# A change to a kernel

A Trainium2 kernel in raw Bass. Each change is traced through the code before it is run; then its result is given, and at the end why.

## The inputs

From the reference program:

~~~python
kernel_name = 'mk_gnn_ffn_d2_gnn_r16_7dde6c'
~~~

The reference program's inputs, by name, type and shape:

~~~text
x: float32 [3125, 256]
src: int32 [103125]
dst: int32 [103125]
edge_attr_8: float32 [103125, 8]
L0_gnn_W: float32 [256, 256]
L0_gnn_a_left: float32 [8, 32]
L0_gnn_a_right: float32 [8, 32]
L0_ffn_gate_w: float32 [256, 16]
L0_ffn_gate_b: float32 [16]
L0_ffn_w1: float32 [16, 256, 512]
L0_ffn_w2: float32 [16, 256, 512]
L0_ffn_w3: float32 [16, 512, 256]
L1_gnn_W1: float32 [256, 256]
L1_gnn_as1: float32 [256]
L1_gnn_ad1: float32 [256]
L1_gnn_b1: float32 [256]
L1_gnn_W2: float32 [256, 256]
L1_gnn_as2: float32 [256]
L1_gnn_ad2: float32 [256]
L1_gnn_b2: float32 [256]
L1_gnn_W3: float32 [256, 256]
L1_gnn_as3: float32 [256]
L1_gnn_ad3: float32 [256]
L1_gnn_b3: float32 [256]
L1_ffn_attention_mask: float32 [8, 1, 1, 256]
L1_ffn_wr: float32 [256, 1]
L1_ffn_br: float32 [1]
L1_ffn_w1: float32 [256, 1024]
L1_ffn_b1: float32 [1024]
L1_ffn_w2: float32 [1024, 256]
L1_ffn_b2: float32 [256]
~~~

## The kernel

This version passes the check below. Parts that the changes do not touch are left out, as marked.

~~~python
import numpy as np
import concourse.bass as bass
from concourse import mybir
from contextlib import ExitStack
F32 = mybir.dt.float32
BF16 = mybir.dt.bfloat16
I32 = mybir.dt.int32
ALU = mybir.AluOpType
ACT = mybir.ActivationFunctionType
AX = mybir.AxisListType
P = 128
N = 3125
D = 256
E = 103125
HEADS, CH = 8, 32
NB = -(-N // P)
# ... lines 17 to 19 left out
NS = SA * SC
# ... lines 21 to 30 left out
SLOPE = 0.2
PAD = 4000.0
BIG = 1024.0
NEG = -1.0e30
WQ, WPQ = 2, WIN // 2
def new_semaphore(nc, g, name):
    s = nc.alloc_semaphore(name)
    g["semaphores"][-1].append(s)
    return s
# ... lines 40 to 47 left out
    def __init__(self, eng, sem, base=0):
        self.eng, self.sem, self.base, self.n = eng, sem, base, 0
# ... lines 50 to 53 left out
    def wait(self):
        self.eng.wait_ge(self.sem, self.base + self.n)
# ... lines 56 to 58 left out
        sb = lambda n, s, d=F32: ctx.enter_context(nc.sbuf_tensor(n, s, d))
        sem = lambda n: new_semaphore(nc, g, n)
# ... lines 61 to 78 left out
        rows = sb("rows", [1, 4, WIN])
        zero = sb("zero_row", [1, WIN])
        psT = [ctx.enter_context(nc.psum_tensor(f"psT{i}", [P, 512], F32)) for i in range(2)]
        s_pad, s_in, s_ci, s_f, s_T, s_Tc, s_mm, s_mmd, s_mmb, s_v, s_w, s_wd, s_wr = (
            sem(n) for n in ("s_pad", "s_in", "s_ci", "s_f", "s_T", "s_Tc", "s_mm", "s_mmd", "s_mmb", "s_v",
                             "s_w", "s_wd", "s_wr"))
        full = (E // P) // P * P
        rest = E // P - full
        tail = E - (E // P) * P
        block = ctx.enter_context(nc.Block())
# ... lines 89 to 141 left out
                    nc.tensor.transpose(psT[n % 2][:, 0:r], ef[0:r, k, q, :], g["ident"][0:r, 0:r]).then_inc(s_T, 1)
# ... lines 143 to 215 left out
        sb = lambda n, s, d=F32: ctx.enter_context(nc.sbuf_tensor(n, s, d))
        sem = lambda n: new_semaphore(nc, g, n)
# ... lines 218 to 235 left out
        s_k, s_c, s_st, s_oh, s_used, s_xst, s_xoh, s_xused, s_log, s_mask = (
            sem(n) for n in ("s_k", "s_c", "s_stage", "s_onehots", "s_used", "s_xstage", "s_xonehots", "s_xused",
                             "s_log", "s_mask"))
        s_out = [sem(f"s_out{i}") for i in range(ROWS)]
        block = ctx.enter_context(nc.Block())
# ... lines 241 to 327 left out
        def _(pool):
            nc.gpsimd.iota(first[:, :], [[-P, WIN]], base=0, channel_multiplier=0,
                           allow_small_or_imprecise_dtypes=True).then_inc(s_c, 1)
# ... lines 331 to 369 left out
FULL = N // P
# ... lines 371 to 387 left out
PART = 5
NPART = NB // PART
EXTRA = N - FULL * P
assert NPART * PART == NB and EXTRA > 0
@phase
def node_phase(nc, g, name, xt, x_in=None, y=None, y_in=None, x_out=None, unit=False, xn_out=None, xn_store=None,
               gelu=False, layernorm=True, add_loops=False):
    with ExitStack() as ctx:
        sb = lambda n, s, d=F32: ctx.enter_context(nc.sbuf_tensor(f"{name}_{n}", s, d))
        sem = lambda n: new_semaphore(nc, g, f"{name}_{n}")
        ps = [ctx.enter_context(nc.psum_tensor(f"{name}_ps{i}", [P, 512], F32)) for i in range(4)]
        s_gelu, s_pad, s_sum, s_c, s_mv, s_sq, s_n, s_T, s_xt, s_out = (
            sem(n) for n in ("s_gelu", "s_pad", "s_sum", "s_c", "s_mv", "s_sq", "s_n", "s_T", "s_xt", "s_out"))
        s_in = [sem(f"s_in{i}") for i in range(NPART)]
# ... lines 402 to 404 left out
            xn = xn_out if xn_out is not None else sb("xn", [P, NB, D])
            st = sb("st", [P, NB, 6])
            mv = sb("mv", [P, NB, 2])
            rs = sb("rs", [P, 4, NB])
# ... lines 409 to 415 left out
        block = ctx.enter_context(nc.Block())
        sums = NPART if y is not None else 0
        if add_loops:
            @block.gpsimd
            def _(pool):
                pool.wait_ge(s_lexp, 1)
                nc.gpsimd.tensor_scalar(lv[:, 2, :], lv[:, 1, :], 1.0, None, ALU.add).then_inc(s_lone, 1)
                pool.wait_ge(s_lln, 1)
                nc.gpsimd.tensor_scalar(lv[:, 3, :], lv[:, 2, :], -1.0, None, ALU.mult).then_inc(s_lneg, 1)
# ... lines 425 to 468 left out
            def step(ins):
                c(ins)
                c.wait()
# ... lines 472 to 541 left out
def project_phase(nc, g, name, xt, hx, w, a_l, a_r, heads, w_is_out_in):
    R = D + 2 * heads
    with ExitStack() as ctx:
        sb = lambda n, s, d=F32: ctx.enter_context(nc.sbuf_tensor(f"{name}_{n}", s, d))
        sem = lambda n: new_semaphore(nc, g, f"{name}_{n}")
        wn = sb("wn", [P, 2, D])
        wT = sb("wT", [P, 2, D])
        A = sb("A", [P, 2, 2 * heads])
        wx = sb("wx", [P, 2, R])
# ... lines 551 to 556 left out
        s_le, s_z, s_a, s_w, s_T, s_Tc, s_A, s_wx, s_h, s_hc, s_l, s_lc, s_st = (
            sem(n) for n in ("s_le", "s_z", "s_a", "s_w", "s_T", "s_Tc", "s_A", "s_wx", "s_h", "s_hc", "s_l", "s_lc", "s_st"))
        block = ctx.enter_context(nc.Block())
# ... lines 560 to 580 left out
        def _(pe):
# ... lines 582 to 584 left out
                    last = nc.tensor.transpose(ps[k][:, m * P:(m + 1) * P], wn[:, m, k * P:(k + 1) * P], g["ident"][:, :])
# ... lines 586 to 594 left out
            for b in range(NB):
# ... lines 596 to 600 left out
                last.then_inc(s_h, 1)
            pe.wait_ge(s_le, 1)
            for j in range(NL):
                nc.tensor.transpose(psl[j % 2][0:LR, 0:P], le[:, j * LR:(j + 1) * LR], g["ident"][:, :]).then_inc(s_l, 1)
        @block.vector
        def _(dve):
            nc.vector.memset(A[:, :, :], 0.0).then_inc(s_z, 1)
            for k in range(2):
                dve.wait_ge(s_T, k + 1)
                nc.vector.tensor_copy(wT[:, k, :], ps[k][:, 0:D]).then_inc(s_Tc, 1)
            dve.wait_ge(s_Tc, 2)
            for k in range(2):
# ... lines 613 to 615 left out
                nc.vector.tensor_copy(wx[:, k, 0:D], io[:, k, :]).then_inc(s_wx, 1)
            for b in range(NB):
                dve.wait_ge(s_h, b + 1)
                nc.vector.tensor_copy(hx[:, b, :], ps[b % 4][:, 0:R]).then_inc(s_hc, 1)
        @block.scalar
        def _(act):
            act.wait_ge(s_hc, NB)
            nc.scalar.activation(le[:, :].rearrange("p (h b) -> p h b", b=NB),
                                 hx[:, :, D + heads:R].rearrange("p b h -> p h b"), ACT.Copy).then_inc(s_le, 1)
            for j in range(NL):
                act.wait_ge(s_l, j + 1)
                nc.scalar.activation(lr[:, 0, j, :], psl[j % 2][0:LR, 0:P], ACT.Copy)
                nc.scalar.activation(lr[:, 1, j, :], psl[j % 2][0:LR, 0:P], ACT.Copy, scale=SLOPE).then_inc(s_lc, 1)
TG = [7, 6, 6, 6]
# ... lines 630 to 865 stand in the diff
def heads_phase(nc, g, hx, y_dram):
    with ExitStack() as ctx:
        sb = lambda n, s, d=F32: ctx.enter_context(nc.sbuf_tensor(f"hd_{n}", s, d))
        sem = lambda n: new_semaphore(nc, g, f"hd_{n}")
        el = sb("el", [P, HG, 2, NS])
        sc = sb("scores", [P, 3, NS])
        mask = sb("mask", [P, 2, NS])
        pT = sb("probsT", [P, 2, 7 * P])
        nm = sb("negmax", [P, 3])
        den = sb("den", [P, 3, HG, 2])
        rden = sb("rden", [P, 3, HG])
        spare = sb("spare", [1, 1])
        oT = sb("sumsT", [P, HG, P])
        fold = sb("fold", [P, CH])
        y = sb("y_stage", [P, 3, P])
        psT = [ctx.enter_context(nc.psum_tensor(f"hd_psT{i}", [P, 1024], F32)) for i in range(2)]
        psO = [ctx.enter_context(nc.psum_tensor(f"hd_psO{i}", [P, 512], F32)) for i in range(3)]
        psY = ctx.enter_context(nc.psum_tensor("hd_psY", [P, 512], F32))
        names = ("s_leaky", "s_nm", "s_exp", "s_turned", "s_copied", "s_products", "s_sum", "s_rden", "s_y", "s_oT", "s_yT",
                 "s_slope", "s_fold")
        s_lk, s_nm, s_ex, s_T, s_ev, s_mm, s_sum, s_rd, s_y, s_oT, s_yT, s_sl, s_fold = (sem(n) for n in names)
        s_mask = [sem(f"s_mask{i}") for i in range(2)]
        s_store = [sem(f"s_store{i}") for i in range(3)]
        s_el = [sem(f"s_el{h}") for h in range(HG)]
        block = ctx.enter_context(nc.Block())
        BLOCKS = PASSES * NB
        UNITS = BLOCKS * HG
        CG = P // CH
        halves = (slice(0, CUT), slice(CUT, NS))
        def load_el(eng, q, h, i):
            rows = (g["el_dram"], g["el_slope_dram"])[i]
            eng.dma_start(el[:, h, i, :], rows[q * HG + h:q * HG + h + 1, 0:NS].broadcast_to([P, NS])).then_inc(s_el[h], 16)
# ... lines 898 to 911 left out
        def _(pool):
            for B in range(BLOCKS):
                q, b = B // NB, B % NB
                pool.wait_ge(s_y, B + 1)
                nc.gpsimd.dma_start(y_dram[b * P:(b + 1) * P, q * P:(q + 1) * P], y[:, B % 3, :]).then_inc(s_store[B % 3], 16)
            for i in range(3):
                pool.wait_ge(s_store[i], 16 * len(range(i, BLOCKS, 3)))
        @block.scalar
        def _(act):
            def exps(u, j):
                B, k = u // HG, u % HG
                if j == 0:
                    act.wait_ge(s_nm, u + 1)
                    if k == 0 and B >= 3:
                        act.wait_ge(s_y, B - 2)
                nc.scalar.activation(sc[:, u % 3, halves[j]], sc[:, u % 3, halves[j]], ACT.Exp, scale=-1.0,
                                     bias=nm[:, u % 3:u % 3 + 1], accum_out=den[:, B % 3, k, j:j + 1]).then_inc(s_ex, 1)
            def copy_out(u, gi):
                n = u * 4 + gi
                act.wait_ge(s_T, n + 1)
                if n >= 2:
                    act.wait_ge(s_mm, n - 1)
                w = TG[gi] * P
                nc.scalar.activation(pT[:, gi % 2, 0:w], psT[gi % 2][:, 0:w], ACT.Copy).then_inc(s_ev, 1)
            def slope_el(h):
                act.wait_ge(s_el[h], 16)
                nc.scalar.activation(el[:, h, 1, :], el[:, h, 0, :], ACT.Copy, scale=SLOPE).then_inc(s_sl, 1)
# ... lines 939 to 952 left out
            nc.vector.tensor_reduce(fold[:, :], g["ident"][:, :].rearrange("p (j c) -> p c j", c=CH), AX.X,
                                    ALU.add).then_inc(s_fold, 1)
# ... lines 955 to 974 left out
            def sums(B):
                i = B % 3
                dve.wait_ge(s_ex, (B + 1) * HG * 2)
                nc.vector.tensor_tensor(rden[:, i, :], den[:, i, :, 0], den[:, i, :, 1], ALU.add).then_inc(s_sum, 1)
                dve.wait_ge(s_sum, B + 1)
                nc.vector.reciprocal(rden[:, i, :], rden[:, i, :]).then_inc(s_rd, 1)
                dve.wait_ge(s_mm, (B + 1) * HG * 4)
                nc.vector.tensor_copy(oT[:, :, :].rearrange("p h n -> p (h n)"), psO[i][:, 0:HG * P]).then_inc(s_oT, 1)
# ... lines 983 to 1004 left out
        def _(pe):
            pe.wait_ge(s_fold, 1)
            def transposes(n):
# ... lines 1008 to 1012 left out
                for t in range(TG[gi]):
                    c0 = (T0[gi] + t) * P
                    r = min(P, NS - c0)
                    last = nc.tensor.transpose(psT[gi % 2][0:r, t * P:(t + 1) * P], sc[:, u % 3, c0:c0 + r], g["ident"][:, :])
                last.then_inc(s_T, 1)
            def products(n):
                u, gi = n // 4, n % 4
                B, h = u // HG, u % HG
                pe.wait_ge(s_ev, n + 1)
                if gi == 0 and h == 0 and B >= 3:
                    pe.wait_ge(s_y, B - 2)
                c0 = (B // NB * HG + h) * CH
                for t in range(TG[gi]):
                    tt = T0[gi] + t
                    r = min(P, NS - tt * P)
                    cg = tt % CG
                    last = nc.tensor.matmul(psO[B % 3][cg * CH:(cg + 1) * CH, h * P:(h + 1) * P], hx[0:r, tt, c0:c0 + CH],
                                            pT[0:r, gi % 2, t * P:(t + 1) * P], start=tt < CG, stop=tt >= sum(TG) - CG)
                last.then_inc(s_mm, 1)
            def transpose_sums(B):
                pe.wait_ge(s_oT, B + 1)
                for h in range(HG):
                    last = nc.tensor.matmul(psY[:, h * CH:(h + 1) * CH], oT[:, h, :], fold[:, :], start=True, stop=True)
                last.then_inc(s_yT, 1)
            transposes(0)
            for n in range(UNITS * 4):
                if n + 1 < UNITS * 4:
                    transposes(n + 1)
                products(n)
# ... lines 1042 to 1047 stand in the diff
HALF = CT * P // 2
assert NCH * CT == NB and HALF <= 512
HB = HID // P
NT = (2 * N + XE * (P - 1)) // P
assert NT % 2 == 0
NPAIR = NT // 2
@phase
def router_phase(nc, g, xt, tok, wgt, tile_e, spare, a):
    with ExitStack() as ctx:
        sb = lambda n, s, d=F32: ctx.enter_context(nc.sbuf_tensor(f"rt_{n}", s, d))
        sem = lambda n: new_semaphore(nc, g, f"rt_{n}")
# ... lines 1059 to 1061 left out
        pr = sb("probs", [P, NB, XE])
# ... lines 1063 to 1072 left out
        before = sb("before", [P, P])
        floor = sb("tile_floor", [P, XE, NB])
        full = sb("tile_used", [P, XE, NB])
# ... lines 1076 to 1099 left out
        s_in, s_io, s_l, s_c, s_z, s_e, s_one, s_hot, s_rank, s_zero, s_clear, s_sel, s_inv = (
            sem(n) for n in ("s_in", "s_io", "s_l", "s_c", "s_z", "s_e", "s_one", "s_hot", "s_rank", "s_zero", "s_clear",
                             "s_selectors", "s_inverse"))
        block = ctx.enter_context(nc.Block())
        rows = lambda b: P if b < FULL else EXTRA
# ... lines 1105 to 1159 left out
        def _(act):
            act.wait_ge(s_z, 1)
            nc.scalar.activation(lg[:, :, :], lg[:, :, :], ACT.Exp).then_inc(s_e, 1)
# ... lines 1163 to 1167 left out
            def step(ins):
                c(ins)
                c.wait()
# ... lines 1171 to 1242 left out
def moe_phase(nc, g, tile_e, tok, wgt, xn_rows, x_rows, a):
    with ExitStack() as ctx:
        sb = lambda n, s, d=F32: ctx.enter_context(nc.sbuf_tensor(f"moe_{n}", s, d))
        sem = lambda n: new_semaphore(nc, g, f"moe_{n}")
# ... lines 1247 to 1249 left out
        xT = sb("xT", [P, 2, 2, P])
# ... lines 1251 to 1255 left out
        psT = ctx.enter_context(nc.psum_tensor("moe_ps_hT", [P, 512], F32))
        psx = ctx.enter_context(nc.psum_tensor("moe_ps_xT", [P, 512], F32))
        pso = [ctx.enter_context(nc.psum_tensor(f"moe_o{i}", [P, 512], F32)) for i in range(2)]
        s_w = [sem(f"s_w{i}") for i in range(4)]
        s_x = [sem(f"s_x{i}") for i in range(2)]
        s_st = sem("s_added")
        s_ready, s_xt, s_xc, s_h1, s_h2, s_sil, s_hid, s_ht, s_hc, s_o, s_y = (
            sem(n) for n in ("s_weights", "s_x_transposed", "s_x_copied", "s_h1", "s_h2", "s_silu", "s_hidden",
                             "s_h_transposed", "s_h_copied", "s_out", "s_y"))
        block = ctx.enter_context(nc.Block())
        ident = g["ident"]
# ... lines 1267 to 1317 left out
            def transpose_x(t, s):
                pe.wait_ge(s_x[s], t * 8 + (16 - 8 * s))
                for k in range(2):
                    last = nc.tensor.transpose(psx[:, k * P:(k + 1) * P], x[:, s, k * P:(k + 1) * P], ident[:, :])
                last.then_inc(s_xt, 1)
            def products(out, s, e, i, done):
                for k in range(2):
                    last = nc.tensor.matmul(out[:, :], xT[:, s, k, :], line(w12[:, bass.ds(e, 1), i, k, :]),
                                            start=k == 0, stop=k == 1)
                last.then_inc(done, 1)
# ... lines 1328 to 1368 left out
            def copy_h(t):
                act.wait_ge(s_ht, t + 1)
                if not first(t, 1):
                    act.wait_ge(s_o, t)
                nc.scalar.activation(hT[:, :, :].rearrange("p m n -> p (m n)"), psT[:, :], ACT.Copy).then_inc(s_hc, 1)
            def step(t, s):
                act.wait_ge(s_h1, t + 1)
                if not first(t, 2):
                    act.wait_ge(s_ht, t - 1)
                nc.scalar.activation(hid[:, s, :], ps1[:, :], ACT.Silu).then_inc(s_sil, 1)
                if not first(t, 1):
                    copy_h(t - 1)
# ... lines 1381 to 1384 left out
            def copy_x(t, s):
                dve.wait_ge(s_xt, t + 1)
                nc.vector.tensor_copy(xT[:, s, :, :].rearrange("p k n -> p (k n)"), psx[:, 0:2 * P]).then_inc(s_xc, 1)
# ... lines 1388 to 1392 left out
            def step(t, s):
                dve.wait_ge(s_sil, t + 1)
                dve.wait_ge(s_h2, t + 1)
                nc.vector.tensor_tensor(hid[:, s, :], hid[:, s, :], ps2[:, :], ALU.mult).then_inc(s_hid, 1)
                if not final(t, 1):
                    copy_x(t + 1, 1 - s)
                if not first(t, 1):
                    copy_y(t - 1, 1 - s)
# ... lines 1401 to 1408 left out
def mod_phase(nc, g, xt, xn, ff, a, x3, out):
    with ExitStack() as ctx:
        sb = lambda n, s, d=F32: ctx.enter_context(nc.sbuf_tensor(f"mod_{n}", s, d))
        sem = lambda n: new_semaphore(nc, g, f"mod_{n}")
# ... lines 1413 to 1433 left out
        (s_wr, s_in, s_k, s_w, s_wt, s_wd, s_row, s_res, s_sum, s_h, s_hid, s_o, s_ff, s_c, s_y1, s_y2, s_st) = (
            sem(n) for n in names)
        block = ctx.enter_context(nc.Block())
# ... lines 1437 to 1565 left out
def program(nc, a, out):
    g = {"semaphores": []}
    with ExitStack() as ctx:
        sb = lambda n, s, d=F32: ctx.enter_context(nc.sbuf_tensor(n, s, d))
        dram = lambda n, s: nc.dram_tensor(n, s, F32).ap()
# ... lines 1571 to 1577 left out
        x1 = dram("x1", [NP + P, D])
        xn1 = dram("xn1_dram", [NP + P, D])
        x3 = dram("x3", [N, D])
        g["ident"] = sb("ident", [P, P])
# ... lines 1582 to 1589 left out
        y_dram = dram("y_dram", [NP, D])
        with ExitStack() as s:
            hx = s.enter_context(nc.sbuf_tensor("hx0", [P, NB, D + 2 * HEADS], F32))
            with ExitStack() as s2:
                xt = s2.enter_context(nc.sbuf_tensor("xt0", [P, 2, NP], F32))
                node_phase(nc, g, "n0", xt, x_in=a["x"], add_loops=True)
                project_phase(nc, g, "p0", xt, hx, a["L0_gnn_W"], a["L0_gnn_a_left"], a["L0_gnn_a_right"], HEADS, True)
            heads_phase(nc, g, hx, y_dram)
        tok = sb("slot_token", [P, NT], I32)
        wgt = sb("slot_gate", [P, NT])
        tile_e = sb("tile_expert", [1, NT], I32)
        with ExitStack() as s:
            xt = s.enter_context(nc.sbuf_tensor("xt1", [P, 2, NP], F32))
            with nc.sbuf_tensor("y1", [P, NB, D], F32) as y:
# ... lines 1604 to 1618 stand in the diff
_INS = ["x", "src", "dst", "L0_gnn_W", "L0_gnn_a_left", "L0_gnn_a_right", "L0_ffn_gate_w", "L0_ffn_gate_b", "L0_ffn_w1",
        "L0_ffn_w2", "L0_ffn_w3", "L1_gnn_W1", "L1_gnn_as1", "L1_gnn_ad1", "L1_gnn_b1", "L1_gnn_W2", "L1_gnn_as2",
        "L1_gnn_ad2", "L1_gnn_b2", "L1_gnn_W3", "L1_gnn_as3", "L1_gnn_ad3", "L1_gnn_b3", "L1_ffn_wr", "L1_ffn_br",
        "L1_ffn_w1", "L1_ffn_b1", "L1_ffn_w2", "L1_ffn_b2"]
def kernel(**inputs):
# ... lines 1624 to 1635 left out
~~~

## The check

Each version is built for the chip and then run in the instruction-level simulator with its race detector on. The run must end, and the outputs must be finite and agree with the reference within bounds. A version can fail by a data race, a semaphore race, a deadlock, NaN or inf, wrong values, a read of memory that it has not written, or a refusal by the build. The simulator fills memory that was never written with NaN and refuses most reads of bytes that still belong to an earlier tile.

## Change 1, to the kernel above

~~~diff
--- before.py
+++ after.py
@@ -630,236 +630,6 @@
 T0 = [sum(TG[:i]) for i in range(4)]
 CUT = T0[2] * P
 assert sum(TG) * P >= NS > (sum(TG) - 1) * P
-@phase
-def attention_phase(nc, g, name, hx, y, heads, h0, H, body, bias=None, y_dram=None):
-    HC = D // heads
-    W = H * HC
-    CG = P // HC if H > 1 else 1
-    assert H == 1 or W == P
-    MS = 2 if H > 1 else 3
-    assert body % 3 == 0 and body % MS == 0
-    with ExitStack() as ctx:
-        sb = lambda n, s, d=F32: ctx.enter_context(nc.sbuf_tensor(f"{name}_{n}", s, d))
-        sem = lambda n: new_semaphore(nc, g, f"{name}_{n}")
-        el = sb("el", [P, H, 2, NS])
-        sc = sb("scores", [P, 3, NS])
-        mask = sb("mask", [P, MS, NS])
-        pT = sb("probsT", [P, 2, 7 * P])
-        nm = sb("negmax", [P, 3])
-        den = sb("den", [P, 3, H, 2])
-        rden = sb("rden", [P, 3, H])
-        spare = sb("spare", [1, 1])
-        bb = sb("bias", [P, D]) if bias is not None else None
-        has = sb("has_edge", [P, NB]) if bias is not None else None
-        psT = [ctx.enter_context(nc.psum_tensor(f"{name}_psT{i}", [P, 1024], F32)) for i in range(2)]
-        psO = [ctx.enter_context(nc.psum_tensor(f"{name}_psO{i}", [P, 512], F32)) for i in range(3)]
-        if H > 1:
-            oT = sb("sumsT", [P, H, P])
-            fold = sb("fold", [P, HC])
-            psY = ctx.enter_context(nc.psum_tensor(f"{name}_psY", [P, 512], F32))
-        s_oT, s_yT, s_sl, s_fold = sem("s_oT"), sem("s_yT"), sem("s_slope_el"), sem("s_fold")
-        names = ("s_leaky", "s_nm", "s_ex", "s_T", "s_ev", "s_mm", "s_sum", "s_rd", "s_has",
-                 "s_y", "s_bias")
-        s_lk, s_nm, s_ex, s_T, s_ev, s_mm, s_sum, s_rd, s_has, s_y, s_bias = (
-            sem(n) for n in names)
-        s_mask = [sem(f"s_mask{i}") for i in range(body)]
-        s_store, s_free = sem("s_store"), sem("s_free")
-        s_el = [sem(f"s_el{h}") for h in range(H)]
-        block = ctx.enter_context(nc.Block())
-        LOOP = (NB - (1 if H > 1 else 2)) // body
-        T_CREDIT, EV_CREDIT, MM_CREDIT, Y_CREDIT, NM_CREDIT = 12, 2, 2, 3, MS * H
-        halves = (slice(0, CUT), slice(CUT, NS))
-        def bodies(eng, emit):
-            with eng.Fori(0, LOOP) as i:
-                emit(i * body, body, False)
-            emit(LOOP * body, NB - LOOP * body, True)
-        def col(t, b, c):
-            return t[:, bass.ds(b, 1), c:c + 1].rearrange("p o c -> p (o c)")
-        def load_el(eng, h):
-            eng.dma_start(el[:, h, 0, :], g["el_dram"][h0 + h:h0 + h + 1, 0:NS].broadcast_to([P, NS])).then_inc(s_el[h], 16)
-        @block.sync
-        def _(sp):
-            load_el(sp, 0)
-            if bias is not None:
-                sp.dma_start(bb[:, :], bias.rearrange("(o n) -> o n", o=1).broadcast_to([P, D])).then_inc(s_bias, 16)
-            def emit(b, n, last):
-                for i in range(n):
-                    sp.wait_ge(s_nm, (b + i) * H + H)
-                    sp.dma_start(mask[:, i % MS, :],
-                                 g["mask_dram"][bass.ds((b + i) * P, P), :]).then_inc(s_mask[i % body], 16)
-            bodies(sp, emit)
-        if y_dram is not None:
-            @block.gpsimd
-            def _(pool):
-                pool.sem_inc(s_free, 3)
-                def emit(b, n, last):
-                    for i in range(n):
-                        pool.wait_ge(s_y, b + (i + 1 + Y_CREDIT))
-                        nc.gpsimd.dma_start(y_dram[bass.ds((b + i) * P, P), h0 * HC:h0 * HC + W], y[:, i % 3, :]).then_inc(s_store, 16)
-                        pool.wait_ge(s_store, (b + i) * 16 + 16)
-                        pool.sem_inc(s_free, 1)
-                bodies(pool, emit)
-        @block.scalar
-        def _(act):
-            def exps(b, k, j):
-                if j == 0:
-                    act.wait_ge(s_nm, b * H + (k + 1 + NM_CREDIT))
-                    if k % H == 0:
-                        act.wait_ge(s_y, b + (k // H + 1))
-                nc.scalar.activation(sc[:, k % 3, halves[j]], sc[:, k % 3, halves[j]], ACT.Exp, scale=-1.0,
-                                     bias=nm[:, k % 3:k % 3 + 1], accum_out=den[:, k // H % 3, k % H, j:j + 1]).then_inc(s_ex, 1)
-            def copy_out(b, k, gi):
-                n = (b * H + k) * 4 + gi
-                act.wait_ge(s_T, n + (T_CREDIT + 1))
-                act.wait_ge(s_mm, n + (MM_CREDIT - 1))
-                w = TG[gi] * P
-                nc.scalar.activation(pT[:, gi % 2, 0:w], psT[gi % 2][:, 0:w], ACT.Copy).then_inc(s_ev, 1)
-            def emit(b, n, last):
-                U = n * H
-                for k in range(U):
-                    for gi in range(4):
-                        copy_out(b, k, gi)
-                        if gi % 2 == 1 and (not last or k + 1 < U):
-                            exps(b, k + 1, gi // 2)
-            def slope_el(h):
-                act.wait_ge(s_el[h], 16)
-                nc.scalar.activation(el[:, h, 1, :], el[:, h, 0, :], ACT.Copy, scale=SLOPE).then_inc(s_sl, 1)
-            slope_el(0)
-            for h in range(1, H):
-                load_el(act, h)
-            exps(0, 0, 0)
-            exps(0, 0, 1)
-            for h in range(1, H):
-                slope_el(h)
-            bodies(act, emit)
-        @block.vector
-        def _(dve):
-            dve.sem_inc(s_y, Y_CREDIT)
-            dve.sem_inc(s_nm, NM_CREDIT)
-            if H > 1:
-                nc.vector.tensor_reduce(fold[:, :], g["ident"][:, :].rearrange("p (j c) -> p c j", c=HC), AX.X,
-                                        ALU.add).then_inc(s_fold, 1)
-            if bias is not None:
-                dve.wait_ge(s_bias, 16)
-            def maxima(b, k):
-                u = b * H + k
-                c = k % 3
-                if k % H == 0:
-                    i = k // H
-                    dve.wait_ge(s_mask[i % body], (b // body + i // body) * 16 + 16 if isinstance(b, int)
-                                else b // body * 16 + (i // body * 16 + 16))
-                if k < H:
-                    dve.wait_ge(s_sl, k + 1)
-                dve.wait_ge(s_T, u * 4 + (T_CREDIT - 8))
-                nc.vector.scalar_tensor_tensor(sc[:, c, :], el[:, k % H, 0, :], col(hx, b + k // H, D + h0 + k % H),
-                                               el[:, k % H, 1, :], ALU.subtract, ALU.min).then_inc(s_lk, 1)
-                dve.wait_ge(s_lk, u + 1)
-                nc.vector.memset(spare[:, :], 0.0)
-                nc.vector.tensor_tensor_reduce(out=sc[:, c, :], in0=sc[:, c, :], in1=mask[:, k // H % MS, :],
-                                               scale=1.0, scalar=3.0e38, op0=ALU.add, op1=ALU.min,
-                                               accum_out=nm[:, c:c + 1]).then_inc(s_nm, 1)
-                if bias is not None:
-                    dve.wait_ge(s_nm, u + (NM_CREDIT + 1))
-                    nc.vector.tensor_scalar(has[:, bass.ds(b + k, 1)], nm[:, c:c + 1], -NEG / 2, None, ALU.is_lt)
-            def sums(b, k):
-                blk = b + k // H
-                i = k // H % 3
-                dve.wait_ge(s_ex, (b * H + k) * 2 + 2)
-                nc.vector.tensor_tensor(rden[:, i, :], den[:, i, :, 0], den[:, i, :, 1], ALU.add).then_inc(s_sum, 1)
-                dve.wait_ge(s_sum, blk + 1)
-                nc.vector.reciprocal(rden[:, i, :], rden[:, i, :]).then_inc(s_rd, 1)
-                dve.wait_ge(s_rd, blk + 1)
-                if bias is not None:
-                    nc.vector.tensor_tensor(rden[:, i, :], rden[:, i, :], has[:, bass.ds(blk, 1)], ALU.mult).then_inc(s_has, 1)
-                    dve.wait_ge(s_has, blk + 1)
-                dve.wait_ge(s_mm, (b * H + k) * 4 + (4 + MM_CREDIT))
-                if y_dram is not None:
-                    dve.wait_ge(s_free, blk + 1)
-                if H > 1:
-                    nc.vector.tensor_copy(oT[:, :, :].rearrange("p h n -> p (h n)"), psO[i][:, 0:H * P]).then_inc(s_oT, 1)
-            def rows(b, k):
-                blk = b + k // H
-                i = k // H % 3
-                if H > 1:
-                    dve.wait_ge(s_yT, blk + 1)
-                o = y[:, bass.ds(blk, 1), :] if y_dram is None else y[:, i:i + 1, :]
-                if bias is None:
-                    nc.vector.tensor_tensor(o.rearrange("p o (h c) -> p (o h) c", h=H),
-                                            psY[:, 0:W].rearrange("p (h c) -> p h c", h=H),
-                                            rden[:, i, :].rearrange("p (h o) -> p h o", o=1).broadcast_to([P, H, HC]),
-                                            ALU.mult).then_inc(s_y, 1)
-                else:
-                    nc.vector.scalar_tensor_tensor(o.rearrange("p o c -> p (o c)"), psO[i][:, 0:D], rden[:, i, 0:1],
-                                                   bb[:, :], ALU.mult, ALU.add).then_inc(s_y, 1)
-            def emit(b, n, last):
-                U = n * H
-                for k in range(U):
-                    if not last or k + 2 < U:
-                        maxima(b, k + 2)
-                    if k == U - 1 or H == 1:
-                        sums(b, k)
-                        rows(b, k)
-                    elif k and k % H == 0:
-                        sums(b, k - 1)
-                    elif k > H and k % H == 1:
-                        rows(b, k - 2)
-            maxima(0, 0)
-            maxima(0, 1)
-            bodies(dve, emit)
-        @block.tensor
-        def _(pe):
-            if H > 1:
-                pe.wait_ge(s_fold, 1)
-            pe.sem_inc(s_T, T_CREDIT)
-            pe.sem_inc(s_mm, MM_CREDIT)
-            pe.sem_inc(s_ev, EV_CREDIT)
-            def transposes(b, n):
-                k, gi = n // 4, n % 4
-                if gi % 2 == 0:
-                    pe.wait_ge(s_ex, (b * H + k) * 2 + (gi // 2 + 1))
-                pe.wait_ge(s_ev, b * H * 4 + (n + EV_CREDIT - 1))
-                for t in range(TG[gi]):
-                    c0 = (T0[gi] + t) * P
-                    r = min(P, NS - c0)
-                    last = nc.tensor.transpose(psT[gi % 2][0:r, t * P:(t + 1) * P], sc[:, k % 3, c0:c0 + r], g["ident"][:, :])
-                last.then_inc(s_T, 1)
-            def products(b, n):
-                k, gi = n // 4, n % 4
-                pe.wait_ge(s_ev, b * H * 4 + (n + EV_CREDIT + 1))
-                if gi == 0 and k % H == 0:
-                    pe.wait_ge(s_y, b + (k // H + 1))
-                h = k % H
-                c0 = (h0 + h) * HC
-                for t in range(TG[gi]):
-                    tt = T0[gi] + t
-                    r = min(P, NS - tt * P)
-                    probs, feats = pT[0:r, gi % 2, t * P:(t + 1) * P], hx[0:r, tt, c0:c0 + HC]
-                    if H > 1:
-                        cg = tt % CG
-                        last = nc.tensor.matmul(psO[k // H % 3][cg * HC:(cg + 1) * HC, h * P:(h + 1) * P], feats, probs,
-                                                start=tt < CG, stop=tt >= sum(TG) - CG)
-                    else:
-                        last = nc.tensor.matmul(psO[k % 3][:, 0:D], probs, feats, start=tt == 0, stop=tt == sum(TG) - 1)
-                last.then_inc(s_mm, 1)
-            def transpose_sums(b, blk):
-                pe.wait_ge(s_oT, b + (blk + 1))
-                for h in range(H):
-                    last = nc.tensor.matmul(psY[:, h * HC:(h + 1) * HC], oT[:, h, :], fold[:, :], start=True, stop=True)
-                last.then_inc(s_yT, 1)
-            def emit(b, n, last):
-                G = n * H * 4
-                for i in range(G):
-                    if not last or i + 1 < G:
-                        transposes(b, i + 1)
-                    products(b, i)
-                    k = i // 4
-                    if H > 1 and i % 4 == 3:
-                        if k and k % H == 0:
-                            transpose_sums(b, k // H - 1)
-                        if k == n * H - 1:
-                            transpose_sums(b, n - 1)
-            transposes(0, 0)
-            bodies(pe, emit)
 HG = P // CH
 PASSES = HEADS // HG
 @phase
@@ -1042,6 +812,381 @@
                 if n % (4 * HG) == 3 and n > 4 * HG:
                     transpose_sums(n // (4 * HG) - 1)
             transpose_sums(BLOCKS - 1)
+R1 = D + 2
+LAYERS = 3
+@phase
+def node_project_phase(nc, g, x_in, wx, hx, el, a):
+    with ExitStack() as ctx:
+        sb = lambda n, s, d=F32: ctx.enter_context(nc.sbuf_tensor(f"np_{n}", s, d))
+        sem = lambda n: new_semaphore(nc, g, f"np_{n}")
+        x = sb("x", [P, NB, D])
+        xn = sb("xn", [P, NB, D])
+        st = sb("st", [P, NB, 6])
+        mv = sb("mv", [P, NB, 2])
+        rs = sb("rs", [P, 4, NB])
+        xT = sb("xT", [P, 2, 2, P])
+        av = sb("a", [P, LAYERS, 2, 2])
+        wT = sb("wT", [P, 2, D])
+        psX = [ctx.enter_context(nc.psum_tensor(f"np_x{i}", [P, 512], F32)) for i in range(2)]
+        psH = [ctx.enter_context(nc.psum_tensor(f"np_h{i}", [P, 512], F32)) for i in range(2)]
+        psW = [ctx.enter_context(nc.psum_tensor(f"np_w{i}", [P, 512], F32)) for i in range(2)]
+        psE = [ctx.enter_context(nc.psum_tensor(f"np_e{i}", [P, 512], F32)) for i in range(2)]
+        names = ("s_pad", "s_c", "s_mv", "s_sqrt", "s_n", "s_xT", "s_xc", "s_h", "s_hc", "s_e", "s_ec",
+                 "s_wT", "s_wTc", "s_wa", "s_wx")
+        (s_pad, s_c, s_mv, s_sq, s_n, s_xT, s_xc, s_h, s_hc, s_e, s_ec, s_wT, s_wTc, s_wa, s_wx) = (
+            sem(n) for n in names)
+        s_w = [sem(f"s_w{l}") for l in range(LAYERS)]
+        s_a = [sem(f"s_a{l}") for l in range(LAYERS)]
+        s_in = [sem(f"s_in{i}") for i in range(NPART)]
+        block = ctx.enter_context(nc.Block())
+        @block.sync
+        def _(sp):
+            for p in range(NPART):
+                b = p * PART
+                full = min(PART, FULL - b)
+                sp.dma_start(x[:, b:b + full, :],
+                             x_in[b * P:(b + full) * P, :].rearrange("(b p) f -> p b f", p=P)).then_inc(s_in[p], 16)
+                if full < PART:
+                    sp.wait_ge(s_pad, 1)
+                    sp.dma_start(x[0:EXTRA, FULL, :], x_in[FULL * P:N, :]).then_inc(s_in[p], 16)
+            for l in range(LAYERS):
+                sp.dma_start(wx[l][:, :, 0:D], a[f"L1_gnn_W{l + 1}"].rearrange("(k p) n -> p k n", p=P)).then_inc(s_w[l], 16)
+                for i, n in enumerate(("as", "ad")):
+                    sp.dma_start(av[:, l, :, i:i + 1], a[f"L1_gnn_{n}{l + 1}"].rearrange("(k p o) -> p k o", p=P, o=1),
+                                 allow_slow_non_contiguous=True).then_inc(s_a[l], 16)
+        @block.vector
+        def _(dve):
+            c = Chain(dve, s_c)
+            def step(ins):
+                c(ins)
+                c.wait()
+            nc.vector.memset(x[:, FULL, :], 0.0).then_inc(s_pad, 1)
+            for p in range(NPART):
+                dve.wait_ge(s_in[p], 16 if p < NPART - 1 else 32)
+                for b in range(p * PART, (p + 1) * PART):
+                    c(nc.vector.bn_stats(st[:, b, :], x[:, b, :]))
+                c.wait()
+                for b in range(p * PART, (p + 1) * PART):
+                    c(nc.vector.bn_aggr(mv[:, b, :], st[:, b, :]))
+            c.wait()
+            nc.vector.tensor_scalar(rs[:, 0, :], mv[:, :, 1], 1e-5, None, ALU.add).then_inc(s_mv, 1)
+            dve.wait_ge(s_sq, 1)
+            step(nc.vector.reciprocal(rs[:, 1, :], rs[:, 1, :]))
+            step(nc.vector.tensor_tensor(rs[:, 2, :], mv[:, :, 1], rs[:, 1, :], ALU.mult))
+            step(nc.vector.tensor_tensor(rs[:, 2, :], rs[:, 2, :], rs[:, 1, :], ALU.mult))
+            nc.vector.tensor_scalar(rs[:, 0, :], rs[:, 2, :], 0.0, 1e-8, ALU.is_equal, ALU.mult).then_inc(s_mv, 1)
+            dve.wait_ge(s_sq, 2)
+            dve.wait_ge(s_mv, 2)
+            step(nc.vector.tensor_tensor(rs[:, 3, :], rs[:, 3, :], rs[:, 0, :], ALU.add))
+            step(nc.vector.reciprocal(rs[:, 3, :], rs[:, 3, :]))
+            step(nc.vector.tensor_tensor(rs[:, 1, :], rs[:, 1, :], rs[:, 3, :], ALU.mult))
+            def copy_h(b):
+                dve.wait_ge(s_h, b + 1)
+                nc.vector.tensor_copy(hx[:, b, :], psH[b % 2][:, 0:R1]).then_inc(s_hc, 1)
+            for b in range(NB):
+                nc.vector.tensor_scalar(xn[:, b, :], x[:, b, :], mv[:, b, 0:1], rs[:, 1, b:b + 1],
+                                        ALU.subtract, ALU.mult).then_inc(s_n, 1)
+                if b >= 4:
+                    copy_h(b - 4)
+            for b in range(NB - 4, NB):
+                copy_h(b)
+        @block.scalar
+        def _(act):
+            for l in range(LAYERS):
+                for k in range(2):
+                    act.wait_ge(s_wT, 2 * l + k + 1)
+                    if l:
+                        act.wait_ge(s_wa, 2 * l)
+                    nc.scalar.activation(wT[:, k, :], psW[k][:, 0:D], ACT.Copy).then_inc(s_wTc, 1)
+                for k in range(2):
+                    act.wait_ge(s_wa, 2 * l + k + 1)
+                    nc.scalar.activation(wx[l][:, k, D:D + 1], psW[k][:, D + 1:D + 2], ACT.Copy, scale=1.0 - SLOPE).then_inc(s_wx, 1)
+                    nc.scalar.activation(wx[l][:, k, D + 1:R1], psW[k][:, D:D + 1], ACT.Copy, scale=-1.0).then_inc(s_wx, 1)
+            act.wait_ge(s_mv, 1)
+            nc.scalar.activation(rs[:, 1, :], rs[:, 0, :], ACT.Sqrt).then_inc(s_sq, 1)
+            act.wait_ge(s_mv, 2)
+            nc.scalar.activation(rs[:, 3, :], rs[:, 2, :], ACT.Sqrt, scale=float(D)).then_inc(s_sq, 1)
+            def copy_x(b):
+                act.wait_ge(s_xT, b + 1)
+                if b >= 2:
+                    act.wait_ge(s_h, b - 1)
+                nc.scalar.activation(xT[:, b % 2, :, :].rearrange("p k n -> p (k n)"), psX[b % 2][:, 0:2 * P],
+                                     ACT.Copy).then_inc(s_xc, 1)
+            def copy_el(b):
+                act.wait_ge(s_e, b + 1)
+                w = min(P, NS - b * P)
+                e = psE[b % 2][:, 0:w]
+                nc.scalar.activation(el[:, 0, b * P:b * P + w], e, ACT.Copy)
+                nc.scalar.activation(el[:, 1, b * P:b * P + w], e, ACT.Copy, scale=SLOPE).then_inc(s_ec, 1)
+            for b in range(NB):
+                copy_x(b)
+                if b >= 3:
+                    copy_el(b - 3)
+            for b in range(NB - 3, NB):
+                copy_el(b)
+        @block.tensor
+        def _(pe):
+            for l in range(LAYERS):
+                pe.wait_ge(s_w[l], 16)
+                if l:
+                    pe.wait_ge(s_wx, 4 * l)
+                for k in range(2):
+                    for m in range(2):
+                        last = nc.tensor.transpose(psW[k][:, m * P:(m + 1) * P], wx[l][:, m, k * P:(k + 1) * P], g["ident"][:, :])
+                    last.then_inc(s_wT, 1)
+                pe.wait_ge(s_wTc, 2 * l + 2)
+                pe.wait_ge(s_a[l], 32)
+                for k in range(2):
+                    for m in range(2):
+                        last = nc.tensor.matmul(psW[k][:, D:D + 2], wT[:, m, k * P:(k + 1) * P], av[:, l, m, :],
+                                                start=m == 0, stop=m == 1)
+                    last.then_inc(s_wa, 1)
+            pe.wait_ge(s_wx, 4)
+            def transpose_x(b):
+                pe.wait_ge(s_n, b + 1)
+                if b >= 2:
+                    pe.wait_ge(s_xc, b - 1)
+                for k in range(2):
+                    last = nc.tensor.transpose(psX[b % 2][:, k * P:(k + 1) * P], xn[:, b, k * P:(k + 1) * P], g["ident"][:, :])
+                last.then_inc(s_xT, 1)
+            def project(b):
+                pe.wait_ge(s_xc, b + 1)
+                if b >= 2:
+                    pe.wait_ge(s_hc, b - 1)
+                for k in range(2):
+                    last = nc.tensor.matmul(psH[b % 2][:, 0:R1], xT[:, b % 2, k, :], wx[0][:, k, :], start=k == 0, stop=k == 1)
+                last.then_inc(s_h, 1)
+            def spread_el(b):
+                pe.wait_ge(s_hc, b + 1)
+                if b >= 2:
+                    pe.wait_ge(s_ec, b - 1)
+                nc.tensor.matmul(psE[b % 2][:, 0:P], hx[:, b, D + 1:R1].broadcast_to([P, P]), g["ident"][:, :],
+                                 start=True, stop=True).then_inc(s_e, 1)
+            for b in range(NB + 2):
+                if b < NB:
+                    transpose_x(b)
+                if 1 <= b <= NB:
+                    project(b - 1)
+                if b >= 2:
+                    spread_el(b - 2)
+@phase
+def layers_phase(nc, g, wx, hx, el, y_last, a):
+    with ExitStack() as ctx:
+        sb = lambda n, s, d=F32: ctx.enter_context(nc.sbuf_tensor(f"ly_{n}", s, d))
+        sem = lambda n: new_semaphore(nc, g, f"ly_{n}")
+        sc = sb("scores", [P, 3, NS])
+        mask = sb("mask", [P, 2, NS])
+        pT = sb("probsT", [P, 2, 7 * P])
+        yb = sb("y", [P, 2, D])
+        xT = sb("xT", [P, 2, P])
+        bb = sb("bias", [P, LAYERS, D])
+        nm = sb("negmax", [P, 3])
+        den = sb("den", [P, 3, 2])
+        rden = sb("rden", [P, 3])
+        has = sb("has_edge", [P, 3])
+        spare = sb("spare", [1, 1])
+        psT = [ctx.enter_context(nc.psum_tensor(f"ly_psT{i}", [P, 1024], F32)) for i in range(2)]
+        psO = [ctx.enter_context(nc.psum_tensor(f"ly_psO{i}", [P, 512], F32)) for i in range(2)]
+        psX = ctx.enter_context(nc.psum_tensor("ly_psX", [P, 512], F32))
+        psH = ctx.enter_context(nc.psum_tensor("ly_psH", [P, 512], F32))
+        names = ("s_bias", "s_leaky", "s_nm", "s_has", "s_exp", "s_turned", "s_copied", "s_products", "s_sum", "s_rden",
+                 "s_y", "s_gelu", "s_xT", "s_xc", "s_h", "s_hc", "s_e", "s_ec")
+        (s_bias, s_lk, s_nm, s_has, s_ex, s_T, s_ev, s_mm, s_sum, s_rd, s_y, s_g, s_xT, s_xc, s_h, s_hc, s_e, s_ec) = (
+            sem(n) for n in names)
+        s_mask = [sem(f"s_mask{i}") for i in range(2)]
+        block = ctx.enter_context(nc.Block())
+        halves = (slice(0, CUT), slice(CUT, NS))
+        BLOCKS = LAYERS * NB
+        @block.sync
+        def _(sp):
+            for B in range(BLOCKS):
+                if B >= 2:
+                    sp.wait_ge(s_nm, B - 1)
+                b = B % NB
+                sp.dma_start(mask[:, B % 2, :], g["mask_dram"][b * P:(b + 1) * P, :]).then_inc(s_mask[B % 2], 16)
+                if B == 1:
+                    for l in range(LAYERS):
+                        sp.dma_start(bb[:, l, :], a[f"L1_gnn_b{l + 1}"].rearrange("(o n) -> o n", o=1).broadcast_to([P, D])).then_inc(s_bias, 16)
+        @block.vector
+        def _(dve):
+            def maxima(B):
+                l, b, c = B // NB, B % NB, B % 3
+                dve.wait_ge(s_mask[B % 2], 16 * (B // 2) + 16)
+                if b == 0 and l:
+                    dve.wait_ge(s_ec, l * NB)
+                if B >= 3:
+                    dve.wait_ge(s_T, 4 * (B - 2))
+                nc.vector.scalar_tensor_tensor(sc[:, c, :], el[l % 2][:, 0, :], hx[l % 2][:, b, D:D + 1], el[l % 2][:, 1, :],
+                                               ALU.subtract, ALU.min).then_inc(s_lk, 1)
+                dve.wait_ge(s_lk, B + 1)
+                nc.vector.memset(spare[:, :], 0.0)
+                nc.vector.tensor_tensor_reduce(out=sc[:, c, :], in0=sc[:, c, :], in1=mask[:, B % 2, :],
+                                               scale=1.0, scalar=3.0e38, op0=ALU.add, op1=ALU.min,
+                                               accum_out=nm[:, c:c + 1]).then_inc(s_nm, 1)
+                dve.wait_ge(s_nm, B + 1)
+                nc.vector.tensor_scalar(has[:, c:c + 1], nm[:, c:c + 1], -NEG / 2, None, ALU.is_lt).then_inc(s_has, 1)
+            def sums(B):
+                c = B % 3
+                dve.wait_ge(s_ex, 2 * B + 2)
+                nc.vector.tensor_tensor(rden[:, c:c + 1], den[:, c, 0:1], den[:, c, 1:2], ALU.add).then_inc(s_sum, 1)
+                dve.wait_ge(s_sum, B + 1)
+                nc.vector.reciprocal(rden[:, c:c + 1], rden[:, c:c + 1]).then_inc(s_rd, 1)
+                dve.wait_ge(s_rd, 2 * B + 1)
+                dve.wait_ge(s_has, B + 1)
+                nc.vector.tensor_tensor(rden[:, c:c + 1], rden[:, c:c + 1], has[:, c:c + 1], ALU.mult).then_inc(s_rd, 1)
+            def rows(B):
+                l, b, c = B // NB, B % NB, B % 3
+                if B == 0:
+                    dve.wait_ge(s_bias, 16 * LAYERS)
+                dve.wait_ge(s_rd, 2 * B + 2)
+                dve.wait_ge(s_mm, 4 * B + 4)
+                if l < LAYERS - 1:
+                    out = yb[:, B % 2, :]
+                    if B >= 2:
+                        dve.wait_ge(s_xT, B - 1)
+                else:
+                    out = y_last[:, b, :]
+                nc.vector.scalar_tensor_tensor(out, psO[B % 2][:, 0:D], rden[:, c:c + 1], bb[:, l, :],
+                                               ALU.mult, ALU.add).then_inc(s_y, 1)
+            def copy_x(B):
+                dve.wait_ge(s_xT, B + 1)
+                if B:
+                    dve.wait_ge(s_h, B)
+                nc.vector.tensor_copy(xT[:, :, :].rearrange("p k n -> p (k n)"), psX[:, 0:2 * P]).then_inc(s_xc, 1)
+            def copy_h(B):
+                l, b = B // NB, B % NB
+                dve.wait_ge(s_h, B + 1)
+                nc.vector.tensor_copy(hx[1 - l % 2][:, b, :], psH[:, 0:R1]).then_inc(s_hc, 1)
+            def copy_el(B):
+                l, b = B // NB, B % NB
+                w = min(P, NS - b * P)
+                dve.wait_ge(s_e, B + 1)
+                e = psX[:, 2 * P:2 * P + w]
+                nc.vector.tensor_copy(el[1 - l % 2][:, 0, b * P:b * P + w], e)
+                nc.vector.tensor_scalar(el[1 - l % 2][:, 1, b * P:b * P + w], e, SLOPE, None, ALU.mult).then_inc(s_ec, 1)
+            for l in range(LAYERS):
+                following = l < LAYERS - 1
+                B0 = l * NB
+                maxima(B0)
+                maxima(B0 + 1)
+                for b in range(NB):
+                    if b + 2 < NB:
+                        maxima(B0 + b + 2)
+                    if following and b >= 2:
+                        copy_el(B0 + b - 2)
+                    if following and b >= 1:
+                        copy_x(B0 + b - 1)
+                    sums(B0 + b)
+                    rows(B0 + b)
+                    if following and b >= 1:
+                        copy_h(B0 + b - 1)
+                if following:
+                    copy_el(B0 + NB - 2)
+                    copy_x(B0 + NB - 1)
+                    copy_h(B0 + NB - 1)
+                    copy_el(B0 + NB - 1)
+        @block.scalar
+        def _(act):
+            def exps(B, j):
+                c = B % 3
+                if j == 0:
+                    act.wait_ge(s_nm, B + 1)
+                    if B >= 3:
+                        act.wait_ge(s_y, B - 2)
+                nc.scalar.activation(sc[:, c, halves[j]], sc[:, c, halves[j]], ACT.Exp, scale=-1.0,
+                                     bias=nm[:, c:c + 1], accum_out=den[:, c, j:j + 1]).then_inc(s_ex, 1)
+            def copy_out(B, gi):
+                n = B * 4 + gi
+                act.wait_ge(s_T, n + 1)
+                if n >= 2:
+                    act.wait_ge(s_mm, n - 1)
+                w = TG[gi] * P
+                nc.scalar.activation(pT[:, gi % 2, 0:w], psT[gi % 2][:, 0:w], ACT.Copy).then_inc(s_ev, 1)
+            def gelu(B):
+                act.wait_ge(s_y, B + 1)
+                nc.scalar.activation(yb[:, B % 2, :], yb[:, B % 2, :], ACT.Gelu).then_inc(s_g, 1)
+            for l in range(LAYERS):
+                following = l < LAYERS - 1
+                B0 = l * NB
+                exps(B0, 0)
+                exps(B0, 1)
+                for b in range(NB):
+                    for gi in range(4):
+                        copy_out(B0 + b, gi)
+                        if gi % 2 == 1 and b + 1 < NB:
+                            exps(B0 + b + 1, gi // 2)
+                        if gi == 1 and following and b >= 1:
+                            gelu(B0 + b - 1)
+                if following:
+                    gelu(B0 + NB - 1)
+        @block.tensor
+        def _(pe):
+            def transposes(n):
+                B, gi = n // 4, n % 4
+                if gi % 2 == 0:
+                    pe.wait_ge(s_ex, 2 * B + gi // 2 + 1)
+                if n >= 2:
+                    pe.wait_ge(s_ev, n - 1)
+                for t in range(TG[gi]):
+                    c0 = (T0[gi] + t) * P
+                    r = min(P, NS - c0)
+                    last = nc.tensor.transpose(psT[gi % 2][0:r, t * P:(t + 1) * P], sc[:, B % 3, c0:c0 + r], g["ident"][:, :])
+                last.then_inc(s_T, 1)
+            def products(n):
+                B, gi = n // 4, n % 4
+                pe.wait_ge(s_ev, n + 1)
+                if gi == 0 and B >= 2:
+                    pe.wait_ge(s_y, B - 1)
+                for t in range(TG[gi]):
+                    tt = T0[gi] + t
+                    r = min(P, NS - tt * P)
+                    last = nc.tensor.matmul(psO[B % 2][:, 0:D], pT[0:r, gi % 2, t * P:(t + 1) * P], hx[B // NB % 2][0:r, tt, 0:D],
+                                            start=tt == 0, stop=tt == sum(TG) - 1)
+                last.then_inc(s_mm, 1)
+            def transpose_x(B):
+                pe.wait_ge(s_g, B + 1)
+                if B:
+                    pe.wait_ge(s_xc, B)
+                    pe.wait_ge(s_ec, B)
+                for k in range(2):
+                    last = nc.tensor.transpose(psX[:, k * P:(k + 1) * P], yb[:, B % 2, k * P:(k + 1) * P], g["ident"][:, :])
+                last.then_inc(s_xT, 1)
+            def project(B):
+                l = B // NB
+                pe.wait_ge(s_xc, B + 1)
+                if B:
+                    pe.wait_ge(s_hc, B)
+                for k in range(2):
+                    last = nc.tensor.matmul(psH[:, 0:R1], xT[:, k, :], wx[l + 1][:, k, :], start=k == 0, stop=k == 1)
+                last.then_inc(s_h, 1)
+            def spread_el(B):
+                l, b = B // NB, B % NB
+                pe.wait_ge(s_hc, B + 1)
+                if B:
+                    pe.wait_ge(s_ec, B)
+                nc.tensor.matmul(psX[:, 2 * P:3 * P], hx[1 - l % 2][:, b, D + 1:R1].broadcast_to([P, P]), g["ident"][:, :],
+                                 start=True, stop=True).then_inc(s_e, 1)
+            for l in range(LAYERS):
+                following = l < LAYERS - 1
+                B0 = l * NB
+                transposes(B0 * 4)
+                for b in range(NB):
+                    for gi in range(4):
+                        n = (B0 + b) * 4 + gi
+                        if n + 1 < (B0 + NB) * 4:
+                            transposes(n + 1)
+                        products(n)
+                        if following and gi == 0 and b >= 2:
+                            spread_el(B0 + b - 2)
+                        if following and gi == 2 and b >= 1:
+                            transpose_x(B0 + b - 1)
+                        if following and gi == 3 and b >= 1:
+                            project(B0 + b - 1)
+                if following:
+                    spread_el(B0 + NB - 2)
+                    transpose_x(B0 + NB - 1)
+                    project(B0 + NB - 1)
+                    spread_el(B0 + NB - 1)
 XE, HID = 16, 512
 CT = 5
 NCH = NB // CT
@@ -1604,15 +1749,16 @@
                 node_phase(nc, g, "n1", xt, x_in=a["x"], y=y, y_in=y_dram, x_out=x1, xn_store=xn1)
             router_phase(nc, g, xt, tok, wgt, tile_e, (x1, xn1), a)
         moe_phase(nc, g, tile_e, tok, wgt, xn1, x1, a)
-        y = sb("y", [P, NB, D])
+        hxb = sb("hx_b", [P, NB, R1])
+        y = hxb[:, :, 0:D]
+        with ExitStack() as s:
+            sbl = lambda n, sh: s.enter_context(nc.sbuf_tensor(n, sh, F32))
+            hxa = sbl("hx_a", [P, NB, R1])
+            el = [sbl(f"el_{i}", [P, 2, NS]) for i in range(2)]
+            wx = [sbl(f"wx_{l}", [P, 2, R1]) for l in range(LAYERS)]
+            node_project_phase(nc, g, x1, wx, hxa, el[0], a)
+            layers_phase(nc, g, wx, (hxa, hxb), el, y, a)
         xt = sb("xt", [P, 2, NP])
-        node_phase(nc, g, "n2", xt, x_in=x1, unit=True)
-        for l in (1, 2, 3):
-            if l > 1:
-                node_phase(nc, g, f"n2{l}", xt, y=y, gelu=True, layernorm=False)
-            with nc.sbuf_tensor(f"hx{l}", [P, NB, D + 2], F32) as hx:
-                project_phase(nc, g, f"p{l}", xt, hx, a[f"L1_gnn_W{l}"], a[f"L1_gnn_as{l}"], a[f"L1_gnn_ad{l}"], 1, False)
-                attention_phase(nc, g, f"a{l}", hx, y, 1, 0, 1, 3, bias=a[f"L1_gnn_b{l}"])
         xn = sb("xn3", [P, NB, D])
         node_phase(nc, g, "n3", xt, x_in=x1, y=y, gelu=True, x_out=x3, xn_out=xn)
         mod_phase(nc, g, xt, xn, y, a, x3, out)
~~~

### Trace

1. Hunks in order.
 - Hunk 1 deletes `attention_phase`, with its `Fori` loops, credits and semaphores.
 - Hunk 2 adds `R1 = 258`, `LAYERS = 3` and `node_project_phase`. It uses `x`, `xn`, `st`, `mv`, `rs`, `xT`, `av`, `wT`, PSUM `psX/psH/psW/psE` two each, and 26 semaphores including the chain.
 - It also adds `layers_phase`: `sc` 3 slots, `mask` 2, `pT` 2, `yb` 2, `xT` 1, `psT` 2x[P,1024], `psO` 2, `psX`, `psH`, 20 semaphores.
 - Hunk 3 makes `y` the view `hxb[:, :, 0:D]`, allocates `hxa`, `el`, `wx`, calls both phases, and moves `xt` after them.

2. Space. With NS at most 3200, `hxa` and `hxb` take 51600 bytes, `el` 51200 and `wx` 6192. In `layers_phase`, `sc` 38400, `mask` 25600, `pT` 7168, and `yb`, `xT`, `bb` 6144 bring the sum to about 186 KB. Usable is about 208 KiB, so the small globals fit. PSUM: 8 banks in the first phase; 4+2+1+1 = 8 in the second. Later phases grow by 200 bytes for the wider `hxb`.

3. `node_project_phase`, loading. For p=4, b=20 and full=4, so two DMAs bring `s_in[4]` to 32, and DVE waits for 32. The second waits for `s_pad`, so the memset of `x[:, 24, :]` precedes the 53 real rows. Each `s_a[l]` gets two DMAs and is waited at 32; each `s_w[l]` at 16. All are full sums, which the Trainium skill (DMA: Bandwidth & Descriptors) requires.

4. Weights. `psW[k][c, r]` becomes W[r, kP+c]; then `wT[:, m, k*P:...]` against `av[:, l, m, :]` gives W·a for the rows of chunk k, the right product. Could PE overwrite `psW` while ACT reads it? The matmuls wait for `s_wTc` 2l+2, and the next transposes wait for `s_wx` 4l, four increments per layer. `wT` reuse waits for `s_wa` 2l. While PE works on `psW[1]`, ACT reads `psW[0]`, another bank. Closed. `start=m == 0` clears the bank's written bits, but the transposed data there is already copied.

5. Score signs. Column D is (1-S)·ad and column D+1 is -as. The score is min(-as-(1-S)ad, -S·as) = min(-s, -S·s)+S·ad, a shift constant along a row, which the softmax cancels. Correct.

6. Normalisation. `rs[:, 0]` is rewritten only after `s_sq` 1, and ACT reads `rs[:, 2]` after `s_mv` 2, which follows the `step` waits. Zero padding rows: var 0, 1/sqrt(1e-5) = 316, norm 0+1e-8, factor 3e10, times (0-0) = 0. No NaN.

7. Pipeline of phase one. PE trip j: `transpose_x(j)`, `project(j-1)`, `spread_el(j-2)`. `spread_el(j-2)` needs `copy_h(j-2)`, which DVE issues after `xn(j+2)`, with no dependence on later PE work. It also needs `copy_el(j-4)`, which ACT does in trip j-1 after `copy_x(j-1)`. Last trip j=26: `spread_el(24)` needs `s_hc` 25 and `s_ec` 23, both in the tail loops. No cycle. Slots of `xT`, `psX`, `psH`, `psE` are guarded by `s_h` b-1, `s_xc` b-1, `s_hc` b-1 and `s_ec` b-1. The stationary operand `hx[:, b, D+1:R1].broadcast_to([P, P])` keeps partitions in dim 0 with step 0 later, so out[i, j] = el[j]. The fast-load step range includes 0 and does not apply to fp32 anyway.

8. `layers_phase`, sync and maxima. `mask(B)` waits for `s_nm` B-1, so `maxima(B-2)` has read the slot. Maxima waits 16·(B//2)+16; for B=24 that is 208, the 13th load of slot 0. Only one load per mask semaphore is outstanding before its wait. `s_bias` is waited at 48 for three DMAs. `sc` slot reuse waits for `s_T` 4(B-2), all transposes of B-3, which themselves followed both exps, so `nm` is free too. `has` is free because `rows` waited for `s_rd` 2B+2.

9. Does `rden` or `den` race? `sums(B)` waits for `s_ex` 2B+2, and `exps(B)` waited for `s_y` B-2, hence `rows(B-3)` complete. Closed. `s_rd` gets two increments per block, matching 2B+1 and 2B+2.

10. Shared bank `psX`, the densest place: `transpose_x` writes columns 0:256 and `spread_el` 256:384, while DVE reads either part. Collision rules go by bank and quadrant (the Trainium skill, PSUM). `transpose_x(B)` waits for `s_xc` B and `s_ec` B, so `copy_x(B-1)` and both ops of `copy_el(B-1)` are finished; the latter pair carries its increment on the second op, and VectorE is a strict FIFO. `spread_el(B)` waits for `s_hc` B+1, and `project(B)` had waited for `s_xc` B+1, so `copy_x(B)` is done. Every write finds the bank idle.

11. Deadlock trace at block b=5, layer 0. DVE: `maxima(7)` needs `s_T` 20; `copy_el(3)` needs `spread_el(3)`, at PE block 5 gi 0, needing `copy_h(3)` from DVE trip 4. `copy_x(4)` needs `transpose_x(4)` at gi 2, needing `gelu(4)` (ACT block 5 gi 1, after `rows(4)`) and `s_ec` 4 from the `copy_el(3)` just done. `rows(5)` needs `s_mm` 24; before products(5,3) PE issues transposes(6,0), needing `exps(6, 0)`, which needs `s_nm` 7 and `s_y` 4. `copy_h(4)` needs `project(4)` at gi 3. All are available. The layer end: PE `spread_el(23)`, `transpose_x(24)`, `project(24)`, `spread_el(24)` against DVE `copy_el(23)`, `copy_x(24)`, `copy_h(24)`, `copy_el(24)`: same order, no crossing.

12. Layer switch, B=25. `maxima(25)` waits for `s_ec` 25. Layer 1 reads `hxb` and `el[1]` and writes `hxa` and `el[0]`. Are there late readers of `hxa`? `copy_h(25)` comes after `rows(25)`, which waited for `s_mm` 104. Layer 2 reads `hxa` and writes `y_last` in `hxb` columns 0:256; layer 1's products from `hxb` ended at `s_mm` 200 before `rows(49)`. PE sees the new `hxa` through `spread_el(49)`, which waits for `s_hc` 50. Closed.

13. `yb` slot: `rows(B)` waits for `s_xT` B-1, after `gelu(B-2)` and `transpose_x(B-2)`. `xT`: `copy_x(B)` waits for `s_h` B. `psO[B % 2]` is reused after `s_y` B-1. `pT` waits for `s_mm` n-1, and `psT` for `s_ev` n-1. The last transpose tile leaves rows r..127 of `psT[1]` columns 640:768, already written by gi=1's sixth tile.

14. The view `y` has row pitch 258. Printed uses are direct slices. The bodies of `node_phase` and `mod_phase` that take `y` are left out; no fault can be rested on them.

15. Weighing. No trip shows an unordered access, a cycle or a wrong product. The riskiest new access is `hxb` taking layer 2's output while it was layer 1's features; `dve.wait_ge(s_mm, 4 * B + 4)` in `rows` closes it, and the `psX` sharing is closed by `s_xc`, `s_ec` and `s_hc`. A pass is expected, with the residual risk in the strided `y` inside unprinted lines.

Verdict before the run: it passes the check (chance of passing: 80 in 100).

### Result

The version passed the check. It also gave the right result on a Trainium2 chip.

## Why change 1 passed

A near version failed with a data race:

~~~text
PsumBankConflict: PSUM bank conflict (core 0): Activation READ(np_e) and the earlier PE WRITE(np_e) both use PSUM bank 6, partitions 0-31, and nothing orders them: the earlier instruction is PE instruction #12614 and engine Activation is only synchronized with PE instructions through #12611.
Prior Instruction I-45515 :  PE Matmult wait:S[np_s_hc]>=2 out=[dt.float32@np_e_set+128:[[512, 128], [1, 128]]] in=[dt.float32@ident_set:[[128, 128], [1, 128]], dt.float32@hx_a_set+515:[[6450, 128], [0, 128]]] start_tensor_calc=True stop_tensor_calc=True tile_size=(128, 128) tile_position=(0, 0)  update:S[np_s_e]++1
[cut]
~~~

From that version to this one:

~~~diff
--- before.py
+++ after.py
@@ -831,5 +831,5 @@
         psH = [ctx.enter_context(nc.psum_tensor(f"np_h{i}", [P, 512], F32)) for i in range(2)]
         psW = [ctx.enter_context(nc.psum_tensor(f"np_w{i}", [P, 512], F32)) for i in range(2)]
-        psE = ctx.enter_context(nc.psum_tensor("np_e", [P, 512], F32))
+        psE = [ctx.enter_context(nc.psum_tensor(f"np_e{i}", [P, 512], F32)) for i in range(2)]
         names = ("s_pad", "s_c", "s_mv", "s_sqrt", "s_n", "s_xT", "s_xc", "s_h", "s_hc", "s_e", "s_ec",
                  "s_wT", "s_wTc", "s_wa", "s_wx")
@@ -916,5 +916,5 @@
                 act.wait_ge(s_e, b + 1)
                 w = min(P, NS - b * P)
-                e = psE[:, b % 2 * P:b % 2 * P + w]
+                e = psE[b % 2][:, 0:w]
                 nc.scalar.activation(el[:, 0, b * P:b * P + w], e, ACT.Copy)
                 nc.scalar.activation(el[:, 1, b * P:b * P + w], e, ACT.Copy, scale=SLOPE).then_inc(s_ec, 1)
@@ -961,5 +961,5 @@
                 if b >= 2:
                     pe.wait_ge(s_ec, b - 1)
-                nc.tensor.matmul(psE[:, b % 2 * P:(b % 2 + 1) * P], hx[:, b, D + 1:R1].broadcast_to([P, P]), g["ident"][:, :],
+                nc.tensor.matmul(psE[b % 2][:, 0:P], hx[:, b, D + 1:R1].broadcast_to([P, P]), g["ident"][:, :],
                                  start=True, stop=True).then_inc(s_e, 1)
             for b in range(NB + 2):
@@ -1148,4 +1148,5 @@
                 if B:
                     pe.wait_ge(s_xc, B)
+                    pe.wait_ge(s_ec, B)
                 for k in range(2):
                     last = nc.tensor.transpose(psX[:, k * P:(k + 1) * P], yb[:, B % 2, k * P:(k + 1) * P], g["ident"][:, :])
~~~

The easiest place to break is the `psE` hand-over in `node_project_phase`. `spread_el(b)` waits for `s_ec` only `if b >= 2`, and then for b-1, so it may run while ACT still copies block b-1. That is safe only because `psE[b % 2]` puts consecutive blocks in different banks; block b-2, which shares the bank, is finished.

The near version kept both halves in one bank, `psE[:, b % 2 * P:...]`. Its message names the pair: the PE matmul with `wait:S[np_s_hc]>=2` writing at `np_e_set+128`, which is block 1, and an Activation read of `np_e`, likely `copy_el(0)`. Block 1 has no `s_ec` wait. Disjoint columns do not help: the PSUM page states, and the message confirms, that the rule goes by bank and 32-partition quadrant.

The same danger exists in `psX`. `transpose_x(B)` writes columns 0:256 while `copy_el(B-1)` may read columns from 256 up. `s_g` B+1 follows only `rows(B)`, which DVE issues before `copy_el(B-1)`, and `s_xc` B covers only `copy_x(B-1)`. The added `pe.wait_ge(s_ec, B)` closes it; a version lacking only that wait was not run.

The trace in hindsight. Step 10 decided most: it tested `psX` by bank rather than by column and named `s_ec` B. Step 7 closed `psE` with "`s_ec` b-1", and step 1's "two each" supplies the separate banks, though the overlap of `spread_el(1)` with `copy_el(0)` was not spelled out. Recounted and right: `s_T` 20, `s_mm` 24, 104 and 200, mask value 208, 8 banks in each phase. Step 14 rested on left-out lines; the pass settles its doubt about the pitch-258 view `y`.

To carry over. When a change double-buffers a PSUM result, or packs two uses into one tensor, check that the halves lie in different banks, or that every TensorE write waits for the other half's reader as well. A wait two blocks back protects only a PSUM slot that shares no bank and 32-partition quadrant with the other slot.
